# A change to a kernel

A Trainium2 kernel in raw Bass. Each change is traced through the code before it is run; then its result is given, and at the end why.

## The inputs

The reference program's inputs, by name, type and shape:

~~~text
x: float32 [32, 128, 512]
cond_1024: float32 [32, 512]
itok_BxS_2_50255: int32 [32, 128]
L0_cond_router_w: float32 [8, 512]
L0_cond_router_t_w: float32 [8, 512]
L0_cond_router_bias: float32 [8]
L0_cond_sw1: float32 [1024, 512]
L0_cond_sw3: float32 [1024, 512]
L0_cond_sw2: float32 [512, 1024]
L0_cond_rw1: float32 [8, 256, 512]
L0_cond_rw2: float32 [8, 512, 256]
L0_ffn_Wp1: float32 [512, 128]
L0_ffn_bp1: float32 [128]
L0_ffn_Wp2: float32 [128, 8]
L0_ffn_bp2: float32 [8]
L0_ffn_W1: float32 [8, 512, 1024]
L0_ffn_b1: float32 [8, 1024]
L0_ffn_W2: float32 [8, 1024, 512]
L0_ffn_b2: float32 [8, 512]
L0_ffn_Wo: float32 [512, 512]
L0_ffn_bo: float32 [512]
L1_cond_time_maa_k: float32 [512]
L1_cond_time_maa_r: float32 [512]
L1_cond_w_recept: float32 [512, 512]
L1_cond_w_key: float32 [16, 512, 1024]
L1_cond_w_value: float32 [16, 1024, 512]
L1_ffn_wf: float32 [512, 512]
L1_ffn_uf: float32 [512, 512]
L1_ffn_bf: float32 [512]
L1_ffn_wi: float32 [512, 512]
L1_ffn_ui: float32 [512, 512]
L1_ffn_bi: float32 [512]
L1_ffn_wc: float32 [512, 512]
L1_ffn_uc: float32 [512, 512]
L1_ffn_bc: float32 [512]
L1_ffn_wo: float32 [512, 512]
L1_ffn_uo: float32 [512, 512]
L1_ffn_bo: float32 [512]
L1_ffn_in_c: float32 [512]
~~~

## The kernel

This version passes the check below. Parts that the changes do not touch are left out, as marked.

~~~python
import concourse.bass as bass
from concourse import mybir
from contextlib import ExitStack
FP32 = mybir.dt.float32
FP32R = mybir.dt.float32r
BF16 = mybir.dt.bfloat16
I32 = mybir.dt.int32
U32 = mybir.dt.uint32
ALU = mybir.AluOpType
ACT = mybir.ActivationFunctionType
AX = mybir.AxisListType.X
P = 128
NB = 32
NTOK = NB * P
D = 512
DC = D // P
# ... lines 17 to 22 left out
CAP = NTOK // EH
# ... lines 24 to 39 left out
def wait_for(eng, sem, n):
    if isinstance(n, int) and n <= 0:
        return
    eng.wait_ge(sem, n)
def wait_apart(eng, sem, n):
    if isinstance(n, int) and n <= 0:
        return
    eng.wait_ge(sem, n)
    eng.nop(nofuse=True)
def software_pipeline(eng, tiles, stages, unroll=1):
    depth = max(lag for lag, _ in stages)
    head = -(-(depth + unroll) // unroll) * unroll
    def step(j, par, block=None):
        for lag, stage in stages:
            i = j - lag
            n = (par - lag) % unroll
            if not isinstance(i, int):
                stage(*((i, n, block + (par - lag - n) // unroll) if unroll > 1 else (i,)))
            elif 0 <= i < tiles:
                stage(*((i, n, i // unroll) if unroll > 1 else (i,)))
    for j in range(head):
        step(j, j % unroll)
    with eng.Fori(head // unroll, tiles // unroll) as block:
        for par in range(unroll):
            step(block * unroll + par, par, block)
    for j in range(tiles, tiles + depth):
        step(j, j % unroll)
def straight(tiles, stages):
    for j in range(tiles + max(lag for lag, _ in stages)):
        for lag, stage in stages:
            if 0 <= j - lag < tiles:
                stage(j - lag)
def product(pe, out, a, w, first, last):
    (a_hi, a_lo), (w_hi, w_lo) = a, w
    pe.matmul(out, a_hi, w_hi, start=first, stop=False, skip_group_check=True)
    pe.matmul(out, a_hi, w_lo, start=False, stop=False, skip_group_check=True)
    return pe.matmul(out, a_lo, w_hi, start=False, stop=last, skip_group_check=True)
# ... lines 77 to 90 left out
def stage_shared(nc, ins, d, keep):
# ... lines 92 to 111 left out
    with ExitStack() as ctx:
        right = lambda n, s, t=FP32: ctx.enter_context(nc.sbuf_tensor("s1_" + n, s, t, side="right"))
        sb = lambda n, s, t=FP32: ctx.enter_context(nc.sbuf_tensor("s1_" + n, s, t))
        ps = lambda n, s, t=FP32: ctx.enter_context(nc.psum_tensor("s1_" + n, s, t))
        S = sems(nc, ctx, "s1_", "const hash_const late_const ~x_in0 ~x_in1 logits_t logits_sum logits bias_ps bias "
                 "half_in00 half_in01 half_in10 half_in11 w_in0 w_in1 "
                 "w_hi w_lo ones sig dve pe_rank ~rec_out zeroed ~zero_out ~route ~tile_in0 ~tile_in1 ~tile_in2 ~tile_in3 "
                 "rw_in0 rw_in1 rw_in2 rw_in3 rw_in4 rw_hi "
                 "xt_in xt_hi xt_lo gu silu hmul h_hi h_lo mm2 o_ready ~o_out0 ~o_out1 one_hot list_ps list_sum hash_members hash_total_read hash_rank_read "
                 "rank_read members rec_done part_in0 part_in1 part_hi part_lo ~part_out0 ~part_out1")
# ... lines 122 to 139 left out
        before = sb("before", [P, P], BF16)
# ... lines 141 to 186 left out
        NG, NG0 = 3, 2
        gate_ps = [ps(f"gate{n}", [P, TG, P]) for n in range(NG)]
        up_ps = [ps(f"up{n}", [P, TG, P]) for n in range(NG)]
        first_ps = ps("first", [P, D])
# ... lines 191 to 271 left out
        def _(act):
# ... lines 273 to 279 left out
            def x_hi(g):
# ... lines 281 to 288 left out
            def split_columns(half, layer):
                act.wait_ge(S[f"half_in{half}{layer}"], 16)
                for k in range(0, DC, 2):
                    act.activation(w_hi[:, layer * DC + k:layer * DC + k + 2, half * D:(half + 1) * D],
                                   columns[half][layer][:, k:k + 2], ACT.Copy).then_inc(S["w_hi"], 1)
            def split_down(q):
                for n in range(2):
                    act.wait_ge(S[f"w_in{n}"], q * 16 + 16)
                    act.activation(d_hi[:, q * 2 + n, :], w_raw[:, n, :], ACT.Copy).then_inc(S["w_hi"], 1)
            def part_hi(v):
# ... lines 299 to 302 left out
                act.activation(part[v % 2][:, 0].bitcast(FP32R), w_raw[:, v % 2], ACT.Copy).then_inc(S["part_hi"], 1)
            def chunks(g):
                banks = NG if g else NG0
                for c in range(HC + 1):
# ... lines 307 to 317 left out
                    if c > 0:
                        act.wait_ge(S["hmul"], g * HC + c)
                        wait_for(act, S["mm2"], g * TG)
                        act.activation(ht_hi[:, c - 1], h[:, (c - 1) % 2], ACT.Copy).then_inc(S["h_hi"], 1)
# ... lines 322 to 325 left out
            def routed_hi(e):
                act.wait_ge(S["gu"], G * HC)
                act.wait_ge(S[f"rw_in{e}"], 16)
                act.activation(keep["w"][:, e, :, 0], keep["w_raw"][e][:, :, 1], ACT.Copy).then_inc(S["rw_hi"], 1)
            def o_out(g):
                for m in range(TG):
# ... lines 332 to 339 left out
                    act.activation(o_sb[:, m % 2], o_ps[m % 2][:], ACT.Copy, scale=1.0 / 3.0).then_inc(S["o_ready"], 1)
# ... lines 341 to 353 left out
        def _(dve):
# ... lines 355 to 370 left out
            def x_lo(g):
                dve.wait_ge(S["xt_hi"], g + 1)
                dve.tensor_tensor(xt_lo[:], x_raw, xt_hi[:], ALU.subtract).then_inc(S["xt_lo"], 1)
            def split_columns(half, layer):
                for k in range(0, DC, 2):
                    u, c = slice(layer * DC + k, layer * DC + k + 2), slice(half * D, (half + 1) * D)
                    dve.wait_ge(S["w_hi"], half * DC + layer * 2 + k // 2 + 1)
                    dve.tensor_tensor(w_lo[:, u, c], columns[half][layer][:, k:k + 2], w_hi[:, u, c],
                                      ALU.subtract).then_inc(S["w_lo"], 1)
            def split_down(q):
                for n in range(2):
                    u = 8 + q * 2 + n
                    dve.wait_ge(S["w_hi"], u + 1)
                    dve.tensor_tensor(d_lo[:, u - 8, :], w_raw[:, n, :], d_hi[:, u - 8, :],
                                      ALU.subtract).then_inc(S["w_lo"], 1)
# ... lines 386 to 391 left out
            def part_lo(v):
                dve.wait_ge(S["part_hi"], v + 1)
                dve.tensor_tensor(part[v % 2][:, 1].bitcast(FP32R), w_raw[:, v % 2], part[v % 2][:, 0].bitcast(FP32R),
                                  ALU.subtract).then_inc(S["part_lo"], 1)
# ... lines 396 to 450 left out
            def gates():
# ... lines 452 to 524 left out
            def hidden(g, c):
# ... lines 526 to 532 left out
                if c > 0:
                    dve.wait_ge(S["h_hi"], g * HC + c)
                    dve.tensor_tensor(ht_lo[:, c - 1], h[:, (c - 1) % 2], ht_hi[:, c - 1],
                                      ALU.subtract).then_inc(S["h_lo"], 1)
# ... lines 537 to 539 left out
            dve.wait_ge(S["const"], 16 * n_const)
# ... lines 541 to 615 left out
        def _(pe):
# ... lines 617 to 663 left out
            def down(g, lists=0):
                first = isinstance(g, int) and g == 0
# ... lines 666 to 683 left out
            pe.wait_ge(S["const"], 16 * n_const)
# ... lines 685 to 725 left out
def stage_routed(nc, ins, d, keep):
    with ExitStack() as ctx:
        sb = lambda n, s, t=FP32: ctx.enter_context(nc.sbuf_tensor("s2_" + n, s, t))
        ps = lambda n, s, t=FP32: ctx.enter_context(nc.psum_tensor("s2_" + n, s, t))
        S = sems(nc, ctx, "s2_", "w_in5 w_in6 w_in7 w_hi w_lo wo_in0 wo_in1 wo_hi wo_lo tx x_hi x_lo mm1 "
# ... lines 731 to 742 left out
        right = lambda n, s, t=FP32: ctx.enter_context(nc.sbuf_tensor("s2_" + n, s, t, side="right"))
        NI = 4
        x_hi = sb("x_hi", [P, 2, DC, P], FP32R)
        x_lo = sb("x_lo", [P, 2, DC, P], FP32R)
# ... lines 747 to 792 left out
        def _(sp):
# ... lines 794 to 798 left out
            for dst, src in ((wp1[:], ins["wp1"]), (wp2[:], ins["wp2"]), (bp1[:], ins["bp1"]),
                             (bp2[:], ins["bp2"].partition_broadcast(NB)), (number[:], ins["c_eight"]),
                             (batch_no[:], ins["c_batch"])):
                sp.dma_start(dst, src).then_inc(S["params_in"], 16)
# ... lines 803 to 805 left out
            def load(i):
                if i == WO_AT[0] + DC - 1:
                    sp.wait_ge(S["wo_lo"], DC)
                    sp.dma_start(wo_raw[:], ins["square"][1]).then_inc(S["wo_in1"], 16)
                if i == WO_AT[1] + DC - 1:
                    sp.wait_ge(S["wo_lo"], 2 * DC)
# ... lines 812 to 814 left out
                if i == CHECKED[0] - 4:
                    sp.wait_ge(S["ordered"], 1)
                    for dst, src in (("bo", "bo"), ("maa_k", "maa_k"), ("maa_r", "maa_r")):
                        sp.dma_start(keep["s4_" + dst][:], ins[src].partition_broadcast(P)).then_inc(S["s4_params_in"], 16)
# ... lines 819 to 843 left out
        def _(pool):
            for i in range(NI, RT):
# ... lines 846 to 849 left out
                if i == ER + 2 * NI + 2 + CHOICE:
                    pool.wait_ge(S["rec_in"], 16)
                    pool.wait_ge(S["wo_lo"], 2 * DC)
# ... lines 853 to 859 left out
        def _(act):
            def x_hi_(i):
                act.wait_ge(S["tx"], i + 1)
                wait_for(act, S["mm1"], i - 1)
                act.activation(x_hi[:, i % 2], tx_ps[i % 2][:], ACT.Copy).then_inc(S["x_hi"], 1)
# ... lines 865 to 868 left out
            def h_hi(i):
                act.wait_ge(S["th"], i + 1)
                wait_for(act, S["mm2"], i - 1)
                act.activation(ht_hi[:, i % 2], th_ps[i % 2], ACT.Copy).then_inc(S["h_hi"], 1)
            def o_copy(i):
                act.wait_ge(S["mm2"], i + 1)
                wait_for(act, S[f"o_out{i % NI}"], i // NI * 16)
                act.activation(o_sb[:, i % NI], o_ps[i % 2][:], ACT.Copy).then_inc(S["o_ready"], 1)
            def late_hi(i):
                n = i - LATE_AT
                if 0 <= n < len(LATE):
                    e, layer = LATE[n]
                    act.wait_ge(S[f"w_in{e}"], 16)
                    act.activation(w[:, e, layer, 0], w_raw[e][:, layer, 1], ACT.Copy).then_inc(S["w_hi"], 1)
            def wo_hi(i):
                if i in wo_piece:
# ... lines 885 to 887 left out
                    act.activation(keep["wo_hi"][:, m, k], quarter(wo_raw)[:, k], ACT.Copy).then_inc(S["wo_hi"], 1)
# ... lines 889 to 901 left out
        def _(dve):
# ... lines 903 to 910 left out
            def x_lo_(i):
                dve.wait_ge(S["x_hi"], i + 1)
                dve.tensor_tensor(x_lo[:, i % 2], tx_ps[i % 2][:], x_hi[:, i % 2], ALU.subtract).then_inc(S["x_lo"], 1)
            def h_lo(i):
                dve.wait_ge(S["h_hi"], i + 1)
                dve.tensor_tensor(ht_lo[:, i % 2], th_ps[i % 2], ht_hi[:, i % 2], ALU.subtract).then_inc(S["h_lo"], 1)
            def late_lo(i):
                n = i - LATE_AT
                if 0 <= n < len(LATE):
                    e, layer = LATE[n]
                    dve.wait_ge(S["w_hi"], n + 1)
                    dve.tensor_tensor(w[:, e, layer, 1], w_raw[e][:, layer, 1], w[:, e, layer, 0],
                                      ALU.subtract).then_inc(S["w_lo"], 1)
            def wo_lo(i):
                if i in wo_piece:
                    m, k = wo_piece[i]
                    dve.wait_ge(S["wo_hi"], DC * m + k + 1)
                    dve.tensor_tensor(keep["wo_lo"][:, m, k], quarter(wo_raw)[:, k], keep["wo_hi"][:, m, k],
                                      ALU.subtract).then_inc(S["wo_lo"], 1)
            new, rank, halves = turn_f[:, 0], turn_f[:, 1], turn_f[:, 2:4]
            run_no, later, is_last = run_f[:, 0], run_f[:, 1], run_f[:, 2]
            def combine():
                dve.wait_ge(S["params_in"], 16 * 6)
# ... lines 934 to 1014 left out
        def _(pe):
# ... lines 1016 to 1023 left out
            def turn_x(i):
                pe.wait_ge(E[f"tile_in{i % NI}"], i // NI * 16 + 16)
                wait_for(pe, S["x_lo"], i - 1)
                for k in range(DC):
                    mm = pe.transpose(tx_ps[i % 2][:, k], x[:, i % NI, k * P:(k + 1) * P], ident[:])
                mm.then_inc(S["tx"], 1)
            def up(i):
                pe.wait_ge(S["x_lo"], i + 1)
# ... lines 1032 to 1080 left out
def stage_ffn(nc, ins, d, keep):
    with ExitStack() as ctx:
        sb = lambda n, s, t=FP32: ctx.enter_context(nc.sbuf_tensor("s4_" + n, s, t))
        ps = lambda n, s, t=FP32: ctx.enter_context(nc.psum_tensor("s4_" + n, s, t))
        S = sems(nc, ctx, "s4_", "rec_in1 hrec_in0 hrec_in1 ~routed1_in ~routed2_in b1_in b2_in "
                 "w1_in0 w1_in1 w2_in00 w2_in01 w2_in10 w2_in11 "
                 "part_y y base x_plus_y ty y_hi y_lo h_ps h_add gelu th h_hi "
                 "h_lo mm2 z_add tz z_hi z_lo mmo x1 x1_out prev_in dx k_part xk r_part xr ~xk_sent txr xr_hi "
                 "xr_lo mmr r_ready ~r_out hashed_in hashed_hi")
        R = keep["routed"]
        S = S | {n: R["s4_" + n] for n in ("rec_in0", "shared_in", "x_in", "params_in", "first_w10", "first_w11", "first_w20", "first_w21")}
# ... lines 1092 to 1096 left out
        right = lambda n, s, t=FP32: ctx.enter_context(nc.sbuf_tensor("s4_" + n, s, t, side="right"))
# ... lines 1098 to 1113 left out
        right("first", [P, (CHOICE_BYTES + FIRST_BYTES) // 4])
        shared, bo, maa_k, maa_r = (keep["s4_" + n] for n in ("shared", "bo", "maa_k", "maa_r"))
# ... lines 1116 to 1127 left out
        wo_hi, wo_lo = keep["wo_hi"], keep["wo_lo"]
# ... lines 1129 to 1149 left out
        def _(sp):
# ... lines 1151 to 1168 left out
            def load_b1(i, n, turn):
                e, new = expert(sp, i), is_new(sp, i)
                wait_apart(sp, S["h_add"], 2 * i)
                sp.dma_start(b1[:], ins["b1"][e].partition_broadcast(P), cond=new).then_inc(S["b1_in"], 16)
            def load_b2(i, n, turn):
                e, new = expert(sp, i), is_new(sp, i)
                wait_apart(sp, S["z_add"], i)
                sp.dma_start(b2[:], ins["b2"][e].partition_broadcast(P), cond=new).then_inc(S["b2_in"], 16)
# ... lines 1177 to 1194 left out
            software_pipeline(sp, NB, [(0, load_rec), (2, load_b2), (1, load_b1), (3, store_x1), (2, load_hashed),
# ... lines 1196 to 1198 left out
        def _(pool):
# ... lines 1200 to 1209 left out
            def add_base(i, n, turn):
# ... lines 1211 to 1216 left out
                pool.tensor_tensor(base[:, n], base_part[:], bo[:], ALU.add).then_inc(S["base"], 1)
            def mix(i, n, turn):
                if not (isinstance(i, int) and i == NB - 1):
                    pool.wait_ge(S["prev_in"], i * 48 + 48)
                    pool.tensor_tensor(dx[:], prev[:], x1[:], ALU.subtract).then_inc(S["dx"], 1)
# ... lines 1222 to 1235 left out
            software_pipeline(pool, NB, [(0, gather), (1, add_base), (3, mix)], 2)
        @block.scalar
        def _(act):
            def load_w1(i, n, turn):
# ... lines 1240 to 1251 left out
                first = isinstance(i, int) and i == 0
                run = 0 if first else i - 1
# ... lines 1254 to 1270 left out
                def stage(i, n, turn):
                    act.wait_ge(S["h_add"], 2 * i + m + 1)
                    wait_for(act, S["th"], 2 * i + m - 1)
                    act.activation(h[:, m], h_pre[:, m], ACT.Gelu).then_inc(S["gelu"], 1)
                return stage
            def h_hi(m):
                def stage(i, n, turn):
                    act.wait_ge(S["th"], 2 * i + m + 1)
                    wait_for(act, S["mm2"], i)
                    act.activation(ht_hi[:, m * DC:(m + 1) * DC], th_ps[m][:], ACT.Copy).then_inc(S["h_hi"], 1)
                return stage
            def part_hi(dst, src, turned, used, per, name):
                def stage(i, n, turn):
                    act.wait_ge(S[turned], i + 1)
                    wait_for(act, S[used], per * i)
                    act.activation(dst[:], src[:], ACT.Copy).then_inc(S[name], 1)
                return stage
            def hashed_hi(i, n, turn):
                if isinstance(i, int) and i == NB - 1:
                    act.wait_ge(S["hashed_in"], 16)
                    for c in range(DC):
                        act.activation(keep["w1_hi"][:, c], keep["w1_raw"][:, c], ACT.Copy).then_inc(S["hashed_hi"], 1)
            def copy_r(i, n, turn):
                act.wait_ge(S["mmr"], i + 1)
                wait_for(act, S["r_out"], i * 16)
                act.activation(r[:], r_ps, ACT.Copy).then_inc(S["r_ready"], 1)
            software_pipeline(act, NB, [
# ... lines 1298 to 1301 left out
        def _(dve):
            def h_add(m):
                def stage(i, n, turn):
                    dve.wait_ge(S["h_ps"], 2 * i + m + 1)
                    if m == 0:
                        dve.wait_ge(S["b1_in"], i * 16 + 16)
                    wait_for(dve, S["gelu"], 2 * i + m - 1)
                    dve.tensor_tensor(h_pre[:, m], h_ps[m][:], b1[:, m * D:(m + 1) * D],
                                      ALU.add).then_inc(S["h_add"], 1)
                return stage
            def h_lo(m):
                def stage(i, n, turn):
                    dve.wait_ge(S["h_hi"], 2 * i + m + 1)
                    dve.tensor_tensor(ht_lo[:, m * DC:(m + 1) * DC], th_ps[m][:], ht_hi[:, m * DC:(m + 1) * DC],
                                      ALU.subtract).then_inc(S["h_lo"], 1)
                return stage
            def part_lo(dst, src, hi, hi_done, name):
                def stage(i, n, turn):
                    dve.wait_ge(S[hi_done], i + 1)
                    dve.tensor_tensor(dst[:], src[:], hi[:], ALU.subtract).then_inc(S[name], 1)
# ... lines 1322 to 1345 left out
            def last_mix(i, n, turn):
                if isinstance(i, int) and i == NB - 1:
                    dve.wait_ge(S["prev_in"], NB * 48)
                    dve.wait_ge(S["xk"], NB - 1)
                    dve.tensor_tensor(dx[:], prev[:], x1[:], ALU.subtract).then_inc(S["dx"], 1)
# ... lines 1351 to 1360 left out
            def hashed_lo(i, n, turn):
                if isinstance(i, int) and i == NB - 1:
                    for c in range(DC):
                        dve.wait_ge(S["hashed_hi"], c + 1)
                        dve.tensor_tensor(keep["w1_lo"][:, c], keep["w1_raw"][:, c], keep["w1_hi"][:, c], ALU.subtract)
            software_pipeline(dve, NB, [
# ... lines 1367 to 1371 left out
        def _(pe):
# ... lines 1373 to 1377 left out
            def up(m):
                def stage(i, n, turn):
                    if m == 0:
                        pe.wait_ge(S["y_lo"], i + 1)
                    wait_for(pe, S["h_add"], 2 * i + m - 1)
                    for k in range(DC):
                        if m == 0 and k % 2 == 0:
                            if isinstance(i, int) and i == 0:
                                pe.wait_ge(S[f"first_w1{k // 2}"], 16 * 2 * len(CHECKED))
                            else:
                                pe.wait_ge(S[f"w1_in{k // 2}"], i * 16)
                        mm = product(pe, h_ps[m][:], (y_hi[:, k], y_lo[:, k]),
                                     (weights("up", 0, k, m), weights("up", 1, k, m)), k == 0, k == DC - 1)
                    mm.then_inc(S["h_ps"], 1)
                return stage
            def turn_h(m):
                def stage(i, n, turn):
                    pe.wait_ge(S["gelu"], 2 * i + m + 1)
                    wait_for(pe, S["h_lo"], 2 * i + m - 1)
                    if m == 0:
                        wait_for(pe, S["r_ready"], min(i - 3, NB) if isinstance(i, int) else i - 3)
                    for k in range(DC):
                        mm = pe.transpose(th_ps[m][:, k], h[:, m, k * P:(k + 1) * P], ident[:])
                    mm.then_inc(S["th"], 1)
                return stage
            def turn(src, ready, dst, free, free_lag, name):
                def stage(i, n, turn):
                    pe.wait_ge(S[ready], i + 1)
                    wait_for(pe, S[free], min(i - free_lag, NB) if isinstance(i, int) else i - free_lag)
                    for k in range(DC):
                        mm = pe.transpose(dst[:, k], src[:, k * P:(k + 1) * P], ident[:])
                    mm.then_inc(S[name], 1)
                return stage
            def down(i, n, turn):
                wait_for(pe, S["z_add"], i)
                for k in range(HC):
# ... lines 1414 to 1419 left out
                    mm = product(pe, z_ps[:], (ht_hi[:, k], ht_lo[:, k]),
# ... lines 1421 to 1423 left out
            def square(out, m, parts, name):
                for k in range(DC):
                    mm = product(pe, out, (parts[0][:, k], parts[1][:, k]), (wo_hi[:, m, k], wo_lo[:, m, k]),
# ... lines 1427 to 1436 left out
            software_pipeline(pe, NB, [
# ... lines 1438 to 1440 left out
def stage_hashed(nc, ins, d, keep):
    with ExitStack() as ctx:
        sb = lambda n, s, t=FP32: ctx.enter_context(nc.sbuf_tensor("s5_" + n, s, t))
        ps = lambda n, s, t=FP32: ctx.enter_context(nc.psum_tensor("s5_" + n, s, t))
        S = sems(nc, ctx, "s5_", "x_in0 x_in1 w1_in w2_in w1_hi w1_lo w2_hi w2_lo tx0 tx1 x_hi0 x_hi1 x_lo0 x_lo1 "
                 "g_in g_hi g_lo h_ps pos relu h_hi h_lo mm2 o_ready0 o_ready1 ~o_out0 ~o_out1 "
                 "rec_in r_in c_in c_turned c_hi u_in u_hi u_lo u_again_in")
# ... lines 1448 to 1455 left out
        keep["c_hi"] = ahead("c_hi", [P, DC, P], 3 * D + 2 * UNITS * HS, FP32R)
        keep["c_lo"] = ahead("c_lo", [P, DC, P], 4 * D + 2 * UNITS * HS, FP32R)
        u, first_c, first_r, first_rec = keep["u"], keep["c"], keep["r"], keep["rec"]
        right = lambda n, s, t=FP32: ctx.enter_context(nc.sbuf_tensor("s5_" + n, s, t, side="right"))
# ... lines 1460 to 1465 left out
        x_hi = right("x_hi", [P, DC, CAP], FP32R)
# ... lines 1467 to 1469 left out
        x_lo = right("x_lo", [P, DC, CAP], FP32R)
# ... lines 1471 to 1489 left out
        def _(sp):
            def load_x(m):
                def stage(e):
                    if isinstance(e, int) and e == 0:
                        sp.wait_ge(F["xk_sent"], 16 * NB)
                    wait_for(sp, S[f"tx{m}"], e)
                    sp.dma_start(x[:, m], d["hash_in"][bass.ds(e * CAP + m * P, P)]).then_inc(S[f"x_in{m}"], 16)
                return stage
            def load_w(name, raw):
                def stage(e):
                    if name == "w1" and isinstance(e, int) and e == 0:
                        return
                    wait_for(sp, S[name + "_lo"], (e - done[name]) * DC)
                    sp.dma_start(raw[:], ins[name + "h"][e]).then_inc(S[name + "_in"], 16)
                return stage
            def store(m):
                def stage(e):
                    sp.wait_ge(S[f"o_ready{m}"], e + 1)
                    sp.dma_start(d["hash_out"][bass.ds(e * CAP + m * P, P)], o_sb[m][:]).then_inc(S[f"o_out{m}"], 16)
                return stage
            def load_ahead(e):
                if isinstance(e, int) and e == EH - 1:
# ... lines 1512 to 1516 left out
                    sp.dma_start(first_c[:], ins["in_c"].partition_broadcast(P)).then_inc(S["c_in"], 16)
# ... lines 1518 to 1526 left out
            software_pipeline(sp, EH, [(0, load_w("w1", w1_raw)), (0, load_x(0)), (0, load_x(1)), (2, store(1)),
# ... lines 1528 to 1533 left out
        def _(act):
            def split_w(name, raw, hi, used, per, c0, c1):
                def stage(e):
                    if isinstance(e, int) and e < done[name]:
                        return
                    if c0 == 0:
                        act.wait_ge(S[name + "_in"], (e - done[name]) * 16 + 16)
                        wait_for(act, S[used], e * per)
                    for c in range(c0, c1):
                        act.activation(hi[:, c], raw[:, c], ACT.Copy).then_inc(S[name + "_hi"], 1)
                return stage
            def g_hi(e):
                wait_apart(act, S["g_in"], e * 16 + 16)
                act.activation(part(keep["wx_hi"], e), g_raw[:], ACT.Copy).then_inc(S["g_hi"], 1)
            def x_hi_(m):
                def stage(e):
                    act.wait_ge(S[f"tx{m}"], e + 1)
                    wait_for(act, S["h_ps"], NQ * e)
                    act.activation(x_hi[:, :, rows(m)], tx_ps[m][:], ACT.Copy).then_inc(S[f"x_hi{m}"], 1)
                return stage
            def relu(q):
                def stage(e):
                    act.wait_ge(S["h_ps"], NQ * e + q + 1)
                    wait_for(act, S["relu"], NQ * e + q - 1)
                    act.activation(pos[:, q % 2], h_ps[q][:], ACT.Relu).then_inc(S["pos"], 1)
                return stage
            def h_hi(q):
                def stage(e):
                    act.wait_ge(S["relu"], NQ * e + q + 1)
                    wait_for(act, S["mm2"], 2 * e)
                    act.activation(quarter(ht_hi, q), quarter(h, q), ACT.Copy).then_inc(S["h_hi"], 1)
                return stage
            def out(m):
                def stage(e):
                    act.wait_ge(S["mm2"], 2 * e + m + 1)
                    wait_for(act, S[f"o_out{m}"], e * 16)
                    act.activation(o_sb[m][:], o_ps[m][:], ACT.Copy).then_inc(S[f"o_ready{m}"], 1)
                return stage
            def unit_hi(first, end):
                def stage(e):
                    if isinstance(e, int) and e == EH - 1:
                        for n in range(first, end):
                            if n < 2:
                                act.wait_ge(S["u_in"], 16)
                                act.wait_ge(S["w1_lo"], (EH - done["w1"]) * DC)
                            else:
                                act.wait_ge(S["h_ps"], EH * NQ)
                            if n >= NST:
                                act.wait_ge(S["u_again_in"], 16)
                            act.activation(u[:, n, 0], staged[:, n % NST], ACT.Copy).then_inc(S["u_hi"], 1)
                return stage
            def state_hi(e):
                if isinstance(e, int) and e == EH - 1:
                    act.wait_ge(S["c_turned"], 1)
                    act.wait_ge(S["h_ps"], EH * NQ)
                    act.activation(keep["c_hi"][:], tx_ps[0][:], ACT.Copy).then_inc(S["c_hi"], 1)
            w1 = lambda c0, c1: split_w("w1", w1_raw, w1_hi, "h_ps", NQ, c0, c1)
            w2 = lambda c0, c1: split_w("w2", w2_raw, w2_hi, "mm2", 2, c0, c1)
            software_pipeline(act, EH, [
# ... lines 1593 to 1597 left out
        def _(dve):
            def split_w(name, raw, hi, lo, c0, c1):
                def stage(e):
                    if isinstance(e, int) and e < done[name]:
                        return
                    for c in range(c0, c1):
                        dve.wait_ge(S[name + "_hi"], (e - done[name]) * DC + c + 1)
                        dve.tensor_tensor(lo[:, c], raw[:, c], hi[:, c], ALU.subtract).then_inc(S[name + "_lo"], 1)
                return stage
            def g_lo(e):
                dve.wait_ge(S["g_hi"], e + 1)
                dve.tensor_tensor(part(keep["wx_lo"], e), g_raw[:], part(keep["wx_hi"], e),
                                  ALU.subtract).then_inc(S["g_lo"], 1)
            def relu2(q):
                def stage(e):
                    dve.wait_ge(S["pos"], NQ * e + q + 1)
                    wait_for(dve, S["h_lo"], NQ * (e - 1) + q + 1)
                    dve.tensor_tensor(quarter(h, q), pos[:, q % 2], h_ps[q][:], ALU.mult).then_inc(S["relu"], 1)
                return stage
            def h_lo(q):
                def stage(e):
                    dve.wait_ge(S["h_hi"], NQ * e + q + 1)
                    dve.tensor_tensor(quarter(ht_lo, q), quarter(h, q), quarter(ht_hi, q),
                                      ALU.subtract).then_inc(S["h_lo"], 1)
                return stage
            def x_lo_(m):
                def stage(e):
                    dve.wait_ge(S[f"x_hi{m}"], e + 1)
                    dve.tensor_tensor(x_lo[:, :, rows(m)], tx_ps[m][:], x_hi[:, :, rows(m)],
                                      ALU.subtract).then_inc(S[f"x_lo{m}"], 1)
                return stage
            def unit_lo(first, end):
                def stage(e):
                    if isinstance(e, int) and e == EH - 1:
                        for n in range(first, end):
                            dve.wait_ge(S["u_hi"], n + 1)
                            dve.tensor_tensor(u[:, n, 1], staged[:, n % NST], u[:, n, 0],
                                              ALU.subtract).then_inc(S["u_lo"], 1)
                return stage
            def state_lo(e):
                if isinstance(e, int) and e == EH - 1:
                    dve.wait_ge(S["c_hi"], 1)
                    dve.tensor_tensor(keep["c_lo"][:], tx_ps[0][:], keep["c_hi"][:], ALU.subtract)
            w1 = lambda c0, c1: split_w("w1", w1_raw, w1_hi, w1_lo, c0, c1)
            w2 = lambda c0, c1: split_w("w2", w2_raw, w2_hi, w2_lo, c0, c1)
            software_pipeline(dve, EH, [
# ... lines 1644 to 1648 left out
        def _(pe):
            def turn_x(m):
                def stage(e):
                    pe.wait_ge(S[f"x_in{m}"], e * 16 + 16)
                    wait_for(pe, S[f"x_lo{m}"], e)
                    for k in range(DC):
                        mm = pe.transpose(tx_ps[m][:, k], x[:, m, k * P:(k + 1) * P], ident[:])
                    mm.then_inc(S[f"tx{m}"], 1)
                return stage
            def up(q):
                def stage(e):
                    if q == 0:
                        for m in range(2):
                            pe.wait_ge(S[f"x_lo{m}"], e + 1)
                        wait_for(pe, S["w1_lo"], (e + 1 - done["w1"]) * DC)
                    wait_for(pe, S["relu"], NQ * (e - 1) + q + 1)
                    for c in range(2):
                        chunk = slice((2 * q + c) * P, (2 * q + c + 1) * P)
                        for k in range(DC):
                            mm = product(pe, h_ps[q][:, c], (w1_hi[:, k, chunk], w1_lo[:, k, chunk]),
                                         (x_hi[:, k], x_lo[:, k]), k == 0, k == DC - 1)
                    mm.then_inc(S["h_ps"], 1)
                return stage
            def down(m):
                def stage(e):
                    wait_for(pe, S[f"o_ready{m}"], e)
                    for k in range(HC):
                        if k % 2 == 0:
                            pe.wait_ge(S["w2_lo"], e * DC + k // 2 + 1)
                            pe.wait_ge(S["h_lo"], NQ * e + k // 2 + 1)
                        mm = product(pe, o_ps[m][:], (ht_hi[:, k, rows(m)], ht_lo[:, k, rows(m)]),
                                     (w2_chunk(w2_hi, k), w2_chunk(w2_lo, k)), k == 0, k == HC - 1)
                    mm.then_inc(S["mm2"], 1)
# ... lines 1682 to 1686 left out
                    for k in range(DC):
                        mm = pe.transpose(tx_ps[0][:, k], first_c[:, k * P:(k + 1) * P], ident[:])
                    mm.then_inc(S["c_turned"], 1)
            software_pipeline(pe, EH, [
                (1, up(0)), (1, up(1)), (1, up(2)), (1, up(3)), (1, turn_state), (0, turn_x(0)), (0, turn_x(1)), (1, down(0)),
                (1, down(1))])
def stage_recurrent(nc, ins, d, keep, out):
    with ExitStack() as ctx:
# ... lines 1695 to 1701 stand in the diff
        NG = 3
        G_G, G_I, G_F = range(NG)
        ident = keep["ident"]
        wx_hi, wx_lo = keep["wx_hi"], keep["wx_lo"]
        u = keep["u"]
        state_w = lambda part, g, k: u[:, 2 * g + k // 2, part, (k % 2) * D:(k % 2 + 1) * D]
        raw = sb("raw", [P, 2, HS])
        uo = raw[:].rearrange("p u (k n) -> p (u k) n", n=D)
        wo_hi, wo_lo = wx_hi[:, 0], wx_lo[:, 0]
        x2t = sb("x2t", [P, NB, DC, P])
        bias = sb("bias", [P, NG, D])
        bo = sb("bo", [P, D])
        gate = sb("gate", [P, NG, D])
        c, c_hi, c_lo = keep["c"], keep["c_hi"], keep["c_lo"]
        x_hi = sb("x_hi", [P, 2, DC, P], FP32R)
        x_lo = sb("x_lo", [P, 2, DC, P], FP32R)
        rec, r = keep["rec"], keep["r"]
        y = sb("y", [P, D])
        x2 = sb("x2", [P, D])
        ct = x2
        g_ps = [[ps(f"g{n}_{g}", [P, D]) for g in range(NG)] for n in range(2)]
# ... lines 1723 to 1731 stand in the diff
            def load(i):
# ... lines 1733 to 1743 stand in the diff
            def load_x1(i, n, turn):
                wait_for(sp, S["p_out"], i - NO + 1)
                sp.dma_start(c_x1[n], d["x1"][i]).then_inc(S[f"x1_in{n}"], 16)
            def store(i, n, turn):
                sp.wait_ge(S["p_out"], i + 1)
                sp.dma_start(out[i], p_out[n]).then_inc(S[f"out{n}"], 16)
            sp.wait_ge(S["c"], NB)
            software_pipeline(sp, NB, [(0, load_x1), (3, store)], NO)
            for n in range(NO):
                sp.wait_ge(S[f"out{n}"], 16 * NB // NO)
        @block.gpsimd
        def _(pool):
            def fetch(i):
                wait_for(pool, S["rec_in"], i * 16)
                wait_apart(pool, S["x2"], i)
                pool.indirect_dma_start(y[:], None, d["hash_out"],
                                        bass.IndirectOffsetOnAxis(rec[:, SLOTH:SLOTH + 1].bitcast(U32), 0)
                                        ).then_inc(S["y_in"], 16)
                pool.wait_ge(S["y_in"], i * 16 + 16)
                pool.wait_ge(S["r_sig"], i + 1)
                wait_for(pool, S["tx"], i)
                pool.tensor_tensor(x2[:], y[:], r[:], ALU.mult).then_inc(S["x2"], 1)
            for m in range(2):
                pool.wait_ge(H[f"o_out{m}"], 16 * EH)
            fetch(0)
            with pool.Fori(1, NB) as i:
                fetch(i)
        @block.scalar
        def _(act):
# ... lines 1773 to 1790 stand in the diff
            def before_output(i, n, turn):
                if isinstance(i, int) and i == NB - 1:
                    act.wait_ge(S["wo_in"], 16)
                    act.wait_ge(S["xpart"], NB * NG)
                    act.activation(wo_hi.rearrange("p k n -> p (k n)"), raw[:].rearrange("p u n -> p (u n)"),
                                   ACT.Copy).then_inc(S["wo_hi"], 1)
                    act.wait_ge(S["x_raw"], NB)
                    for t in range(2):
                        p_hi(t, t, 0, early=True)
            def c_part(s):
                if isinstance(s, int) and s == NB:
                    return
                act.wait_ge(S["tc"], s)
# ... lines 1804 to 1824 stand in the diff
                    else:
                        dve.wait_ge(S["gates"], (i - 1) * NG + g + 1)
                    wait_for(dve, S["c"], i)
                    dve.tensor_tensor(gate[:, g], g_ps[n][g][:], bias[:, g], ALU.add).then_inc(S["added"], 1)
                dve.wait_ge(S["acted"], i * NG + 2)
                dve.tensor_tensor(gate[:, G_I], gate[:, G_I], gate[:, G_G], ALU.mult).then_inc(S["ig"], 1)
                dve.wait_ge(S["acted"], i * NG + 3)
                dve.tensor_tensor(gate[:, G_F], gate[:, G_F], c[:], ALU.mult).then_inc(S["fc"], 1)
                dve.wait_ge(S["ig"], i + 1)
                dve.wait_ge(S["fc"], i + 1)
# ... lines 1835 to 1845 stand in the diff
                    dve.tensor_tensor(wo_lo.rearrange("p k n -> p (k n)"), raw[:].rearrange("p u n -> p (u n)"),
                                      wo_hi.rearrange("p k n -> p (k n)"), ALU.subtract).then_inc(S["wo_lo"], 1)
                    for t in range(2):
                        p_lo(t, t, 0, early=True)
            def c_part(s):
                if isinstance(s, int) and s == NB:
                    return
# ... lines 1853 to 1871 stand in the diff
                pe.wait_ge(S["x2"], i + 1)
                wait_for(pe, S["x_raw"], i)
                for k in range(DC):
                    mm = pe.transpose(tx_ps[:, k], x2[:, k * P:(k + 1) * P], ident[:])
                mm.then_inc(S["tx"], 1)
            def x_part(gs):
                def stage(i, n, turn):
                    pe.wait_ge(S["x_lo"], i + 1)
                    for g in gs:
# ... lines 1881 to 1894 stand in the diff
                if isinstance(i, int) and i == 0:
                    return
                pe.wait_ge(S["c_lo"], i)
                for g in range(NG):
                    for k in range(DC):
                        mm = product(pe, g_ps[n][g][:], (c_hi[:, k], c_lo[:, k]),
                                     (state_w(0, g, k), state_w(1, g, k)), False, k == DC - 1)
                    mm.then_inc(S["gates"], 1)
            def turn_c(s):
                pe.wait_ge(S["c"], s)
                wait_for(pe, S["c_lo"], s - 1)
                for k in range(DC):
# ... lines 1907 to 1918 stand in the diff
                if isinstance(i, int) and i == NB - 1:
                    pe.wait_ge(S["wo_lo"], 1)
# ... lines 1921 to 1938 stand in the diff
    "r_bias": ([ER], FP32), "rw": ([ER, P, DC * HR + RC * D], FP32), "sw": ([12, P, HS], FP32),
    "wp1": ([P, DC, P], FP32), "wp2": ([P, ER], FP32), "bp1": ([P, 1], FP32), "bp2": ([ER], FP32),
    "w1": ([ER, P, DC, HS], FP32), "w2": ([ER, P, DC, HS], FP32), "b1": ([ER, HS], FP32), "b2": ([ER, D], FP32),
    "square": ([2, P, DC * D], FP32), "bo": ([D], FP32), "maa_k": ([D], FP32),
    "maa_r": ([D], FP32), "cond": ([NB, D], FP32), "w1h": ([EH, P, DC, HS], FP32),
    "w2h": ([EH, P, DC, HS], FP32), "gate_x": ([EH, P, 3 * DC * D // EH], FP32), "gate_w": ([8, P, HS], FP32), "gate_bias": ([3, D], FP32),
    "uo": ([P, 2 * HS], FP32), "bo_r": ([D], FP32), "in_c": ([D], FP32),
    "c_batch": ([NB, 1], FP32), "c_eight": ([NB, ER], FP32),
# ... lines 1947 to 1965 left out
def lay_out(x, cond_1024, itok_BxS_2_50255, L0_cond_router_w, L0_cond_router_t_w, L0_cond_router_bias, L0_cond_sw1,
# ... lines 1967 to 1989 left out
    a.update(wp1=chunked(L0_ffn_Wp1), wp2=L0_ffn_Wp2, bp1=L0_ffn_bp1[:, None], bp2=L0_ffn_bp2,
             w1=by_expert(L0_ffn_W1), w2=by_expert(L0_ffn_W2), b1=L0_ffn_b1, b2=L0_ffn_b2,
             square=np.stack([square(L0_ffn_Wo), square(L1_cond_w_recept.T)]), bo=L0_ffn_bo, maa_k=L1_cond_time_maa_k,
# ... lines 1993 to 1995 left out
    a.update(w1h=by_expert(L1_cond_w_key), w2h=by_expert(L1_cond_w_value),
# ... lines 1997 to 1999 left out
             bo_r=L1_ffn_bo, in_c=L1_ffn_in_c)
    a.update(constants())
    return a
def build(nc, ins, out):
    with ExitStack() as ctx:
# ... lines 2005 to 2013 left out
        with ExitStack() as two:
            for n in ("wo_hi", "wo_lo"):
# ... lines 2016 to 2031 left out
    ins = {n: nc.dram_tensor("in_" + n, shape, dtype, kind="ExternalInput").ap() for n, (shape, dtype) in SHAPES.items()}
# ... lines 2033 to 2035 left out
~~~

## The check

Each version is built for the chip and then run in the instruction-level simulator with its race detector on. The run must end, and the outputs must be finite and agree with the reference within bounds. A version can fail by a data race, a semaphore race, a deadlock, NaN or inf, wrong values, a read of memory that it has not written, or a refusal by the build. The simulator fills memory that was never written with NaN and refuses most reads of bytes that still belong to an earlier tile.

## Change 1, to the kernel above

~~~diff
--- before.py
+++ after.py
@@ -1695,7 +1695,7 @@
         sb = lambda n, s, t=FP32: ctx.enter_context(nc.sbuf_tensor("s6_" + n, s, t))
         ps = lambda n, s, t=FP32: ctx.enter_context(nc.psum_tensor("s6_" + n, s, t))
         S = sems(nc, ctx, "s6_", "params_in wo_in wo_hi wo_lo rec_in ~y_in r_in r_sig x2 tx x_raw x_hi x_lo xpart "
-                 "gates added acted ig fc c tc c_hi c_lo uo_in ct_ready const_ps const "
+                 "gates added acted ig fc c tc c_hi c_lo late_in uo_in ct_ready const_ps const "
                  "p_hi p_lo p_ps p_add p_tanh x1_in0 x1_in1 x1_in2 x1_in3 p_out out0 out1 out2 out3")
         H = keep["hashed"]
         ctx.enter_context(nc.sbuf_tensor("s6_loaded_ahead", [P, STATE_BYTES // 4], FP32, side="right"))
@@ -1723,9 +1723,11 @@
         tx_ps = ps("tx_ps", [P, DC, P])
         tc_ps = ps("tc_ps", [P, DC, P])
         NO = 4
+        EARLY_P = 3
         c_x1 = [bias[:, 0], bias[:, 1], bias[:, 2], gate[:, 0]]
         p_out = [r[:], y[:], gate[:, 1], c[:]]
         p_sum = [x2[:], gate[:, 2]]
+        p_ps = [g_ps[n % 2][n // 2][:] for n in range(NO)]
         block = ctx.enter_context(nc.Block(no_gpsimd_drain=True))
         @block.sync
         def _(sp):
@@ -1733,11 +1735,14 @@
                 wait_for(sp, S["x2"], i)
                 sp.dma_start(rec[:], d["rec"][i]).then_inc(S["rec_in"], 16)
                 sp.dma_start(r[:], d["r"][i]).then_inc(S["r_in"], 16)
+            sp.wait_ge(S["y_in"], 16)
             for g in range(NG):
                 sp.dma_start(bias[:, g], ins["gate_bias"][g].partition_broadcast(P)).then_inc(S["params_in"], 16)
-            sp.dma_start(bo[:], ins["bo_r"].partition_broadcast(P)).then_inc(S["params_in"], 16)
+            load(1)
+            load(2)
+            sp.dma_start(bo[:], ins["bo_r"].partition_broadcast(P)).then_inc(S["late_in"], 16)
             sp.dma_start(raw[:], ins["gate_w"][UNITS:UNITS + 2].rearrange("u p n -> p u n")).then_inc(S["wo_in"], 16)
-            with sp.Fori(1, NB) as i:
+            with sp.Fori(3, NB) as i:
                 load(i)
             sp.wait_ge(S["wo_lo"], 1)
             sp.dma_start(raw[:].rearrange("p u n -> p (u n)"), ins["uo"]).then_inc(S["uo_in"], 16)
@@ -1773,18 +1778,18 @@
             def r_sigmoid(i):
                 wait_for(act, S["r_in"], i * 16)
                 act.activation(r[:], r[:], ACT.Sigmoid).then_inc(S["r_sig"], 1)
-            def x_parts(i):
+            def x_parts(i, n, turn):
                 act.wait_ge(S["tx"], i + 1)
                 act.activation(x2t[:, i], tx_ps[:], ACT.Copy).then_inc(S["x_raw"], 1)
                 act.wait_ge(S["x_raw"], i + 1)
-                wait_apart(act, S["xpart"], i * NG)
-                act.activation(x_hi[:, 0], x2t[:, i], ACT.Copy).then_inc(S["x_hi"], 1)
+                wait_apart(act, S["xpart"], (i - 1) * NG)
+                act.activation(x_hi[:, n], x2t[:, i], ACT.Copy).then_inc(S["x_hi"], 1)
             def gates(i, n, turn):
                 for g, f in ((G_G, ACT.Tanh), (G_I, ACT.Sigmoid), (G_F, ACT.Sigmoid)):
                     act.wait_ge(S["added"], i * NG + g + 1)
                     act.activation(gate[:, g], gate[:, g], f).then_inc(S["acted"], 1)
             def p_hi(i, n, turn, early=False):
-                if isinstance(i, int) and i < 2 and not early:
+                if isinstance(i, int) and i < NO and not early:
                     return
                 wait_apart(act, S["p_ps"], i - 1)
                 act.activation(x_hi[:, n], x2t[:, i], ACT.Copy).then_inc(S["p_hi"], 1)
@@ -1804,21 +1809,23 @@
                 act.activation(c_hi[:], tc_ps[:], ACT.Copy).then_inc(S["c_hi"], 1)
             software_pipeline(act, NB, [
                 (0, lambda i, n, turn: r_sigmoid(i)), (2, before_output), (2, gates),
-                (2, lambda i, n, turn: c_part(i + 1)), (0, lambda i, n, turn: x_parts(i))], 2)
+                (2, lambda i, n, turn: c_part(i + 1)), (0, x_parts)], 2)
+            p_hi(2, 0, 1, early=True)
             act.wait_ge(S["tc"], NB)
             act.activation(ct[:], tc_ps[:].rearrange("p k n -> p (k n)"), ACT.Copy).then_inc(S["ct_ready"], 1)
+            p_hi(3, 1, 1, early=True)
             def p_tanh(i, n, turn):
                 act.wait_ge(S["p_add"], i + 1)
                 act.activation(p_sum[n], p_sum[n], ACT.Tanh).then_inc(S["p_tanh"], 1)
-            software_pipeline(act, NB, [(0, p_hi), (1, p_tanh)], 2)
+            software_pipeline(act, NB, [(0, p_hi), (2, p_tanh)], 2)
         @block.vector
         def _(dve):
             def x_lo_(i, n, turn):
                 dve.wait_ge(S["x_hi"], i + 1)
-                dve.tensor_tensor(x_lo[:, 0], x2t[:, i], x_hi[:, 0], ALU.subtract).then_inc(S["x_lo"], 1)
+                dve.tensor_tensor(x_lo[:, n], x2t[:, i], x_hi[:, n], ALU.subtract).then_inc(S["x_lo"], 1)
             def gates(i, n, turn):
                 if isinstance(i, int) and i == 0:
-                    dve.wait_ge(S["params_in"], 64)
+                    dve.wait_ge(S["params_in"], 48)
                 for g in (G_G, G_I, G_F):
                     if isinstance(i, int) and i == 0:
                         dve.wait_ge(S["xpart"], g + 1)
@@ -1835,11 +1842,14 @@
                 wait_for(dve, S["tc"], i)
                 dve.tensor_tensor(c[:], gate[:, G_F], gate[:, G_I], ALU.add).then_inc(S["c"], 1)
             def p_lo(i, n, turn, early=False):
-                if isinstance(i, int) and i < 2 and not early:
+                if isinstance(i, int) and i < EARLY_P and not early:
                     return
                 n = n % 2
                 dve.wait_ge(S["p_hi"], i + 1)
                 dve.tensor_tensor(x_lo[:, n], x2t[:, i], x_hi[:, n], ALU.subtract).then_inc(S["p_lo"], 1)
+            def p_lo_rest(i, n, turn):
+                if not isinstance(i, int) or i > EARLY_P:
+                    p_lo(i, n, turn)
             def before_output(i, n, turn):
                 if isinstance(i, int) and i == NB - 1:
                     dve.wait_ge(S["wo_hi"], 1)
@@ -1853,19 +1863,22 @@
                 dve.wait_ge(S["c_hi"], s)
                 dve.tensor_tensor(c_lo[:], tc_ps[:], c_hi[:], ALU.subtract).then_inc(S["c_lo"], 1)
             software_pipeline(dve, NB, [(2, before_output), (2, gates), (2, lambda i, n, turn: c_part(i + 1)), (0, x_lo_)], 2)
+            p_lo(2, 2, 0, early=True)
+            p_lo(3, 3, 0)
+            dve.wait_ge(S["late_in"], 16)
             dve.wait_ge(S["const_ps"], 1)
             dve.tensor_tensor(bo[:], g_ps[0][2][:], bo[:], ALU.add).then_inc(S["const"], 1)
             dve.wait_ge(S["const"], 1)
             def p_add(i, n, turn):
                 dve.wait_ge(S["p_ps"], i + 1)
                 wait_for(dve, S["p_out"], i - 1)
-                dve.tensor_tensor(p_sum[n % 2], g_ps[n % 2][0][:], bo[:], ALU.add).then_inc(S["p_add"], 1)
+                dve.tensor_tensor(p_sum[n % 2], p_ps[n], bo[:], ALU.add).then_inc(S["p_add"], 1)
             def p_out_(i, n, turn):
                 dve.wait_ge(S["p_tanh"], i + 1)
                 dve.wait_ge(S[f"x1_in{n}"], turn * 16 + 16)
                 wait_for(dve, S[f"out{n}"], turn * 16)
                 dve.tensor_tensor(p_out[n], p_sum[n % 2], c_x1[n], ALU.add).then_inc(S["p_out"], 1)
-            software_pipeline(dve, NB, [(0, p_lo), (1, p_add), (2, p_out_)], NO)
+            software_pipeline(dve, NB, [(2, p_add), (0, p_lo_rest), (3, p_out_)], NO)
         @block.tensor
         def _(pe):
             def turn_x(i, n, turn):
@@ -1881,14 +1894,14 @@
                         wait_for(pe, S["added"], (i - 2) * NG + g + 1)
                         for k in range(DC):
                             at_zero = isinstance(i, int) and i == 0
-                            mm = product(pe, g_ps[n][g][:], (x_hi[:, 0, k], x_lo[:, 0, k]),
+                            mm = product(pe, g_ps[n][g][:], (x_hi[:, n, k], x_lo[:, n, k]),
                                          (wx_hi[:, g, k], wx_lo[:, g, k]), k == 0 and not at_zero,
                                          k == DC - 1 and at_zero)
                         mm.then_inc(S["xpart"], 1)
                 return stage
-            def first_c_part():
-                for g in range(NG):
-                    for k in range(DC):
+            def first_c_part(parts):
+                for g, ks in parts:
+                    for k in ks:
                         product(pe, g_ps[0][g][:], (c_hi[:, k], c_lo[:, k]), (state_w(0, g, k), state_w(1, g, k)),
                                 k == 0, False)
             def c_part(i, n, turn):
@@ -1907,12 +1920,14 @@
                     mm = pe.transpose(tc_ps[:, k], c[:, k * P:(k + 1) * P], ident[:])
                 mm.then_inc(S["tc"], 1)
             def p(i, n, turn, early=False):
-                if isinstance(i, int) and i < 2 and not early:
+                if isinstance(i, int) and i < EARLY_P and not early:
                     return
                 pe.wait_ge(S["p_lo"], i + 1)
-                wait_for(pe, S["p_add"], i - 1)
+                wait_for(pe, S["p_add"], i - NO + 1)
+                if isinstance(i, int) and i == NO - 1:
+                    pe.wait_ge(S["added"], (NB - 1) * NG + G_I + 1)
                 for k in range(DC):
-                    mm = product(pe, g_ps[n][0][:], (x_hi[:, n, k], x_lo[:, n, k]), (wo_hi[:, k], wo_lo[:, k]),
+                    mm = product(pe, p_ps[n], (x_hi[:, n % 2, k], x_lo[:, n % 2, k]), (wo_hi[:, k], wo_lo[:, k]),
                                  k == 0, k == DC - 1)
                 mm.then_inc(S["p_ps"], 1)
             def first_outputs(i, n, turn):
@@ -1921,18 +1936,26 @@
                     pe.wait_ge(S["added"], i * NG + 1)
                     for t in range(2):
                         p(t, t, 0, early=True)
-            first_c_part()
+            def turn_first(first):
+                def stage(i, n, turn):
+                    if first == (isinstance(i, int) and i == 1) and not (isinstance(i, int) and i == 0):
+                        turn_x(i, n, turn)
+                return stage
+            first_c_part([(G_G, range(DC)), (G_I, range(DC)), (G_F, range(DC // 2))])
+            turn_x(0, 0, 0)
+            first_c_part([(G_F, range(DC // 2, DC))])
             software_pipeline(pe, NB, [
                 (2, c_part), (1, x_part((0, 1))), (2, first_outputs), (2, lambda i, n, turn: turn_c(i + 1)),
-                (1, x_part((2,))),
-                (0, turn_x)], 2)
+                (0, turn_first(True)), (1, x_part((2,))),
+                (0, turn_first(False))], 2)
+            p(2, 2, 0, early=True)
             pe.wait_ge(S["ct_ready"], 1)
             pe.wait_ge(S["uo_in"], 16)
             for k in range(DC):
                 mm = pe.matmul(g_ps[0][2][:], ct[:, k * P:(k + 1) * P], uo[:, k],
                                start=(k == 0), stop=(k == DC - 1))
             mm.then_inc(S["const_ps"], 1)
-            software_pipeline(pe, NB, [(1, p)], 2)
+            software_pipeline(pe, NB, [(1, p)], NO)
 SHAPES = {
     "x_rows": ([NTOK, D], FP32), "xt_groups": ([8, P, NB // 8, DC, P], FP32),
     "ids": ([P, NB], I32), "cond_t": ([P, DC, NB], FP32), "rt_w": ([P, DC, ER], FP32), "r_w": ([P, DC, ER], FP32),
~~~

### Trace

1. The diff, in order.
 - Semaphores: `late_in` is new.
 - Names: `EARLY_P = 3`; `p_ps` maps n = 0..3 to `g_ps[0][0]`, `g_ps[1][0]`, `g_ps[0][1]`, `g_ps[1][1]`.
 - SP: waits on `y_in`, loads `bias` three times, runs `load(1)` and `load(2)`, loads `bo` on `late_in`, then `raw`; the loop starts at 3.
 - ACT: `x_parts` uses slot n and waits for `(i - 1) * NG`; `p_hi` skips below 4; `p_hi(2)` and `p_hi(3)` are issued by hand; `p_tanh` has lag 2.
 - DVE: `x_lo_` uses slot n; `params_in` is 48; `p_lo(2)` and `p_lo(3)` are by hand; `late_in` wait; `p_add` reads `p_ps[n]`; lags 2, 0, 3.
 - PE: slot n in `x_part`; `first_c_part` is split around `turn_x(0, 0, 0)`; `turn_x(1)` moves ahead; `p` rotates over four banks; `p(2)` is by hand; unroll is NO.

2. SP start. Can `sp.wait_ge(S["y_in"], 16)` starve anyone? `y_in` reaches 16 from pool `fetch(0)`, which waits only for `H["o_out"]`. `load(1)` needs `x2` 1: `y_in` 16 and `r_sig` 1, whose ACT wait is `r_in` 0, skipped. `load(2)` needs `x2` 2: `rec_in` 16, `r_sig` 2 and `tx` 1. `r_sigmoid(1)` follows ACT `x_parts(0)`, which needs `tx` 1 and `xpart` -3, skipped. `tx` 1 comes from `turn_x(0, 0, 0)`, which needs `x2` 1 only. No cycle. The bias DMAs precede these, so DVE `gates(0)` gets its 48.

3. Counts. Three bias DMAs give exactly 48, the whole of `params_in`. `bo` alone gives `late_in` 16, and DVE waits for that before adding into `bo`. As the Trainium skill's DMA page says, only the full increment means that data has landed; both waits ask for the full count. `Fori(3, NB)` with the two explicit loads covers 1..31 once each. Each load of `rec` and `r` still follows `x2` i, hence the previous reads.

4. Split first product. Does a transpose inside the `G_F` group damage it? `g_ps[0][2]` gets k = 0, 1 with `start` at k = 0; `turn_x(0)` writes `tx_ps`; then k = 2, 3 come with start False. Each tensor is 512 fp32, 2 KiB, one bank. The skill's PSUM page limits the clearing to the bank written, so the gate bank keeps its bits. For i = 0 `x_part` starts with False and adds on.

5. `turn_first`. i = 0: both copies skip, because `turn_x(0)` was issued already. i = 1: only `True` runs. i = 2, 3 and symbolic i: only `False` runs. Thus `tx` reaches 32 in all. At PE j = 1 `turn_x(1)` needs `x2` 2 and `x_raw` 1, both obtainable from step 2 without `xpart` 3. ACT `gates(0)` comes only at j = 2.

6. Two x slots. `x_parts(i)` overwrites slot i % 2, last read by `x_part(i - 2)`. The wait `(i - 1) * NG` is exactly its completion: i = 2 waits 3, i = 31 waits 90. DVE's `x_lo_(i)` follows `x_hi` i + 1, so it inherits this. PE lag 1 gives n = (par - 1) % 2 = i % 2, matching ACT and DVE. PE step j needs `x_lo` j, from `x_parts(j - 1)`, whose `tx` j is from the previous PE step. Steady state closes.

7. Could the newly early slot 1 land on a stage-5 `o_sb` still being stored? ACT writes it after `tx` 2, behind `x2`, behind `y_in`, behind pool's `H["o_out"]` waits. That ordering closes it, and the bias loads are ordered the same way.

8. End of recurrence, i = 31. ACT `before_output` waits `xpart` 96, then writes `wo_hi`, `p_hi(0)`, `p_hi(1)`; all x slots are free. PE waits `wo_lo` 1 and `added` 94. `p(0)` writes `g_ps[0][0]`, read for tile 30 by `added` 91; `p(1)` writes `g_ps[1][0]`, read at 94. `p(2)` writes `g_ps[0][1]`, read at 92. `p(3)` writes `g_ps[1][1]`, read at 95: the code waits `(NB - 1) * NG + G_I + 1` = 31·3 + 2 = 95. The constant goes to `g_ps[0][2]`, read at 93. No bank is shared with a pending reader.

9. Manual parts. `p_hi(2)` waits `p_ps` 1, freeing slot 0; `p_hi(3)` waits `p_ps` 2, freeing slot 1. DVE `p_lo(2)` and `p_lo(3)` wait `p_hi` 3 and 4. `p_lo(3)` precedes the constant on DVE: is that circular? ACT reaches `p_hi(3)` after `tc` 32, and `tc` needs `c` 32, already issued by DVE; `ct_ready` needs no DVE constant. PE then needs `uo_in`, which needs `wo_lo`. It proceeds.

10. Counts of p. ACT head is 4, so all int `p_hi` skip and the loop starts at 4. DVE head is 8: ints 4..7 pass `i > EARLY_P`, then symbolic. PE head is 8: 0..2 skip, 3..7 run. Each index runs once, and at tails lags 2 and 3 drain.

11. Steady order. DVE step j: `p_add(j-2)`, `p_lo(j)`, `p_out_(j-3)`. ACT step j: `p_hi(j)`, `p_tanh(j-2)`. PE `p(i)` waits `p_ps` reuse through `p_add` i - 3. For j = 10: `p_add(8)` needs `p_ps` 9 and `p_out` 7 (`p_out_(6)`, DVE step 9). `p(8)` needs `p_lo` 9 (step 8) and `p_add` 5. `p_lo(10)` needs `p_hi(10)`, after `p_ps` 9 and `p_tanh(7)`, which needs `p_add(7)` at DVE step 9. `p_out_(7)` needs `p_tanh(7)`. For j = 4, `p_hi(4)` waits `p_ps` 3, given by `p(2)`. The last, `p_add(31)`, at j = 33, needs `p(31)` from PE j = 32. No wait points forward.

12. Buffers. `p_sum` has two slots; `p_add(i)` waits `p_out` i - 1, so `p_out_(i-2)` has read its slot. `p_sum[0]` is `x2`, which is `ct`; DVE first writes it after `const_ps`, after PE read it. `p_out[3]` is `c`, read by `turn_c(32)` before `const_ps`. The `x1` target `gate[:, 0]` is loaded after `c` 32, when `ig` has read it. `p_add(i)` and the PE write of `p(i+4)` share a bank, but the PE waits for that add.

13. New operands: the same tensors and engines with other slot indices; PE writes fp32 PSUM and DVE reads one PSUM input. The definition of `sems` is left out; one more name is small beside the lists of earlier stages.

14. Weighing: no fault was met. The riskiest new access is `p(3)` writing `g_ps[1][1]` while the last gates may still be read there, closed by `pe.wait_ge(S["added"], (NB - 1) * NG + G_I + 1)`. The forecast is a pass, with residual doubt over left-out lines.

Verdict before the run: it passes the check (chance of passing: 89 in 100).

### Result

The version passed the check. It also gave the right result on a Trainium2 chip.

## Why change 1 passed

A near version deadlocked:

~~~text
DeadlockException: Deadlock detected!
simulate(): machine quiescent with 7 timeline(s) still parked — deadlock:
  Core 0: ACT waits for DVE, DVE waits for ACT.
  The program has branches, so an instruction said to be still to come may never run.
  Core 0: ACT is stuck at I-21939 (Activation, kernel.py:1818): s6_p_add (Sem189) is 0 and must be >= 1. DVE I-22175 (TensorTensor, kernel.py:1874) would add 1, but comes 4 instructions after I-22169, where DVE is stuck; 11 more instructions would add to it.
[cut]
~~~

From that version to this one:

~~~diff
--- before.py
+++ after.py
@@ -1790,5 +1790,5 @@
                     act.activation(gate[:, g], gate[:, g], f).then_inc(S["acted"], 1)
             def p_hi(i, n, turn, early=False):
-                if isinstance(i, int) and i < EARLY_P and not early:
+                if isinstance(i, int) and i < NO and not early:
                     return
                 wait_apart(act, S["p_ps"], i - 1)
@@ -1814,4 +1814,5 @@
             act.wait_ge(S["tc"], NB)
             act.activation(ct[:], tc_ps[:].rearrange("p k n -> p (k n)"), ACT.Copy).then_inc(S["ct_ready"], 1)
+            p_hi(3, 1, 1, early=True)
             def p_tanh(i, n, turn):
                 act.wait_ge(S["p_add"], i + 1)
~~~

The fragile place is the hand-over between ACT and DVE after the recurrence. DVE issues `p_lo(3, 3, 0)` before the constant and before its output pipeline, so `p_hi` must reach 4 before `p_add(0)` can run. ACT's `p_tanh(0)` needs `p_add` 1.

In this version `p_hi(3, 1, 1, early=True)` stands before ACT's pipeline. It needs only `p_ps` 2, which the early `p(0)` and `p(1)` give, so `p_hi` reaches 4 without any `p_add`. The guard `i < NO` then keeps the pipeline from issuing tile 3 again.

In the near version the guard was `i < EARLY_P` and the early call was absent. ACT's head then met `p_tanh(0)` at step 2, and `p_hi(3)` only at step 3. The message has ACT stuck at the `p_tanh` activation with `s6_p_add` 0, and DVE stuck at I-22169, four instructions before the `p_add` that would help. It does not name DVE's semaphore; that wait is likely the one for `p_hi` 4 in `p_lo(3)`.

The deciding rule comes from the code: each engine meets its waits in issue order, so the `p_hi` increment that DVE needs before its first `p_add` must precede ACT's first `p_tanh`. The message confirms the cycle.

The trace in hindsight. The forecast was right. Step 9 decided it: it asked whether `p_lo(3)` ahead of the constant is circular and closed that through the early `p_hi(3)`, though it did not say that `p_tanh(0)` must come later on ACT. Step 10 is false in "PE head is 8: 0..2 skip, 3..7 run": with lag 1 the head runs tiles 3 to 6, and tile 7 is the first in the loop; each tile still runs once. Step 13 left `sems` open, and the pass settles that the added name builds. Step 7 rested on left-out lines for which earlier buffer the second x slot covers. The simulator pass settles the ordering doubts for this program in the check; the chip run gave the right result.

To carry over. When one engine's work for a tile is moved ahead of its pipeline, check that the engine feeding it issues the matching work before its own first wait on that pipeline, and that each skip guard agrees with the calls issued by hand.
